# A change to a kernel

A Trainium2 kernel in raw Bass. Each change is traced through the code before it is run; then its result is given, and at the end why.

## The inputs

From the reference program:

~~~python
kernel_name = 'mk_xattn_seq_d4_seqx_r8_68c3e7'
~~~

The reference program's inputs, by name, type and shape:

~~~text
x: float32 [32, 64, 256]
ctx_2048: float32 [32, 64, 256]
mask_1x1xSxS2_fc1: float32 [1, 1, 64, 64]
mask_Bx1xSxS2_ff1: float32 [32, 1, 64, 64]
mask_BxS2_ik0: int32 [32, 64]
L0_xattn_ln1_s: float32 [256]
L0_xattn_ln1_b: float32 [256]
L0_xattn_w_qkv: float32 [256, 768]
L0_xattn_b_qkv: float32 [768]
L0_xattn_w_ao: float32 [256, 256]
L0_xattn_b_ao: float32 [256]
L0_xattn_ln2_s: float32 [256]
L0_xattn_ln2_b: float32 [256]
L0_xattn_w_q: float32 [256, 256]
L0_xattn_b_q: float32 [256]
L0_xattn_w_kv: float32 [256, 512]
L0_xattn_b_kv: float32 [512]
L0_xattn_w_co: float32 [256, 256]
L0_xattn_b_co: float32 [256]
L0_xattn_ln3_s: float32 [256]
L0_xattn_ln3_b: float32 [256]
L0_xattn_w1: float32 [256, 1024]
L0_xattn_b1: float32 [1024]
L0_xattn_w2: float32 [1024, 256]
L0_xattn_b2: float32 [256]
L1_xattn_q_w: float32 [256, 256]
L1_xattn_q_b: float32 [256]
L1_xattn_kv_w: float32 [256, 512]
L1_xattn_kv_b: float32 [512]
L1_xattn_out_w: float32 [256, 256]
L1_xattn_out_b: float32 [256]
L1_xattn_postnorm_w: float32 [256]
L1_xattn_mlp_w1: float32 [256, 1024]
L1_xattn_mlp_b1: float32 [1024]
L1_xattn_mlp_w2: float32 [1024, 256]
L1_xattn_mlp_b2: float32 [256]
L2_xattn_ln1_scale: float32 [256]
L2_xattn_ln1_offset: float32 [256]
L2_xattn_wq1: float32 [256, 2048]
L2_xattn_bq1: float32 [2048]
L2_xattn_wk1: float32 [256, 2048]
L2_xattn_bk1: float32 [2048]
L2_xattn_wv1: float32 [256, 2048]
L2_xattn_bv1: float32 [2048]
L2_xattn_wo1: float32 [2048, 256]
L2_xattn_bo1: float32 [256]
L2_xattn_bias_k1: float32 [1, 1, 16, 128]
L2_xattn_bias_v1: float32 [1, 1, 16, 128]
L2_xattn_ln2_scale: float32 [256]
L2_xattn_ln2_offset: float32 [256]
L2_xattn_wq2: float32 [256, 2048]
L2_xattn_bq2: float32 [2048]
L2_xattn_wk2: float32 [256, 2048]
L2_xattn_bk2: float32 [2048]
L2_xattn_wv2: float32 [256, 2048]
L2_xattn_bv2: float32 [2048]
L2_xattn_wo2: float32 [2048, 256]
L2_xattn_bo2: float32 [256]
L2_xattn_bias_k2: float32 [1, 1, 16, 128]
L2_xattn_bias_v2: float32 [1, 1, 16, 128]
L2_xattn_ln_mlp_scale: float32 [256]
L2_xattn_ln_mlp_offset: float32 [256]
L2_xattn_w_fc1: float32 [256, 1024]
L2_xattn_b_fc1: float32 [1024]
L2_xattn_w_fc2: float32 [1024, 256]
L2_xattn_b_fc2: float32 [256]
L3_xattn_ln1_w: float32 [256]
L3_xattn_ln1_b: float32 [256]
L3_xattn_ln2_w: float32 [256]
L3_xattn_ln2_b: float32 [256]
L3_xattn_maa_x: float32 [256]
L3_xattn_maa_w1: float32 [256, 160]
L3_xattn_maa_w2: float32 [5, 32, 256]
L3_xattn_maa_stack: float32 [5, 256]
L3_xattn_time_decay: float32 [256]
L3_xattn_decay_w1: float32 [256, 64]
L3_xattn_decay_w2: float32 [64, 256]
L3_xattn_faaaa: float32 [32, 8]
L3_xattn_Wr: float32 [256, 256]
L3_xattn_Wk: float32 [256, 256]
L3_xattn_Wv: float32 [256, 256]
L3_xattn_Wg: float32 [256, 256]
L3_xattn_Wo: float32 [256, 256]
L3_xattn_gn_w: float32 [256]
L3_xattn_gn_b: float32 [256]
L3_xattn_ffn_maa_k: float32 [256]
L3_xattn_ffn_maa_r: float32 [256]
L3_xattn_ffn_Wk: float32 [256, 256]
L3_xattn_ffn_Wr: float32 [256, 256]
L3_xattn_ffn_Wv: float32 [256, 256]
~~~

## The kernel

This version passes the check below. Parts that the changes do not touch are left out, as marked.

~~~python
import numpy as np
from contextlib import ExitStack
import concourse.bass as bass
from concourse import mybir
F32 = mybir.dt.float32
I32 = mybir.dt.int32
ALU = mybir.AluOpType
ACT = mybir.ActivationFunctionType
AX = mybir.AxisListType
BATCH, SEQ, DIM = 32, 64, 256
P = 128
PER_TILE = P // SEQ
TILES = BATCH // PER_TILE
ROUNDS = TILES // 2
DC = DIM // P
HIDDEN = 4 * DIM
HC = HIDDEN // P
HEADS, HEAD = 16, 16
PAIRS = HEADS // 2
MASKED = 10000.0
MINUS_INF = -1.0e30
# ... lines 22 to 24 left out
        self.sem, self.engine, self.per_round, self.n = sem, engine, per_round, 0
        self.loop_pass = None
    def begin(self, n=0):
        self.n = n
    def mark(self, instruction):
        self.n += 1
        return instruction.then_inc(self.sem, 1)
    def wait(self, i):
        through = i if self.loop_pass is None else self.loop_pass
        self.engine.wait_ge(self.sem, through * self.per_round + self.n)
    def check(self, ahead=0):
        n = self.n - ahead
        assert n == self.per_round, f"links per round: {n}, stated {self.per_round}"
def count(i, per_round, k):
    return i * per_round + k + 1
# ... lines 40 to 57 left out
        links.loop_pass = 0
# ... lines 59 to 104 left out
WIDE = 128
L2_VECTOR_LINKS = HEADS * 4
# ... lines 107 to 144 left out
        def sb(name, shape, dtype=F32):
            return held.enter_context(nc.sbuf_tensor("l0_" + name, shape, dtype))
# ... lines 147 to 159 left out
        pad = [sb(f"pad{s}", [P, 1]) for s in range(2)]
        minus_half = sb("minus_half", [P, 1])
        xn = [sb(f"xn{s}", [P, DIM]) for s in range(2)]
        hT = [sb(f"hT{s}", [P, DC, P]) for s in range(2)]
        cT = [sb(f"cT{s}", [P, DC, P]) for s in range(2)]
        qT = [sb(f"qT{s}", [P, DC, P]) for s in range(2)]
        kT = [sb(f"kT{s}", [P, DC, 2, P]) for s in range(2)]
        vp = [sb(f"vp{s}", [P, PER_TILE, PAIRS, 2, HEAD + 1]) for s in range(2)]
        probs = [sb(f"probs{s}", [P, 4, 2 * DC, SEQ]) for s in range(2)]
        row_max = [sb(f"row_max{s}", [P, HEADS]) for s in range(2)]
        pT = [sb(f"pT{s}", [P, PAIRS, P]) for s in range(2)]
        inv_sum = [sb(f"inv_sum{s}", [P, HEADS]) for s in range(2)]
# ... lines 172 to 177 left out
        ps_s = held.enter_context(nc.psum_tensor("l0_ps_s", [P, 4, BANK], F32))
        ps_a = [held.enter_context(nc.psum_tensor(f"l0_ps_a{s}", [P, BANK], F32)) for s in range(2)]
        ps_b = [held.enter_context(nc.psum_tensor(f"l0_ps_b{s}", [P, BANK], F32)) for s in range(2)]
        x_loaded = [sem(f"x_loaded{s}") for s in range(2)]
# ... lines 182 to 185 left out
        set_up = sem("set_up")
        scores_read = sem("scores_read")
        vector_set_up = sem("vector_set_up")
        vector_step = sem("vector_step")
# ... lines 190 to 193 left out
        hT_ready = [sem(f"hT_ready{s}") for s in range(2)]
        cT_in_psum = [sem(f"cT_in_psum{s}") for s in range(2)]
        cT_ready = [sem(f"cT_ready{s}") for s in range(2)]
        k_in_psum = [sem(f"k_in_psum{s}") for s in range(2)]
        v_in_psum = [sem(f"v_in_psum{s}") for s in range(2)]
        q_in_psum = [sem(f"q_in_psum{s}") for s in range(2)]
        q_ready = [sem(f"q_ready{s}") for s in range(2)]
        k_ready = [sem(f"k_ready{s}") for s in range(2)]
        v_ready = [sem(f"v_ready{s}") for s in range(2)]
        s_in_psum = [sem(f"s_in_psum{s}") for s in range(2)]
        s_masked = [sem(f"s_masked{s}") for s in range(2)]
        shifted = [sem(f"shifted{s}") for s in range(2)]
        p_ready = [sem(f"p_ready{s}") for s in range(2)]
        pT_in_psum = [sem(f"pT_in_psum{s}") for s in range(2)]
        pT_lo_ready = [sem(f"pT_lo_ready{s}") for s in range(2)]
        pT_hi_ready = [sem(f"pT_hi_ready{s}") for s in range(2)]
        o_in_psum = [sem(f"o_in_psum{s}") for s in range(2)]
# ... lines 211 to 219 left out
        wq = [w["l0_w_qkv"][:, :, 0:DIM], w["l0_w_q"][:, :, :]]
        wk = [w["l0_w_qkv"][:, :, DIM:2 * DIM], w["l0_w_kv"][:, :, 0:DIM]]
        wv = [w["l0_w_qkv"][:, :, 2 * DIM:3 * DIM], w["l0_w_kv"][:, :, DIM:2 * DIM]]
        wo = [w["l0_w_ao"], w["l0_w_co"]]
        w1, w2 = w["l0_w1"], w["l0_w2"]
        scale = HEAD ** -0.5
# ... lines 226 to 278 left out
            def residual(n):
                return lambda i, s: residual_with_bias(n, s, x_tile[s] if n == 0 else res[s], ("l0_b_ao", "l0_b_co", "l0_b2")[n])
# ... lines 281 to 291 left out
            def queries(i, a, s):
                act.wait_ge(q_in_psum[s], count(i, 2, a))
                for c in range(DC):
                    last = nc.scalar.activation(qT[s][:, c, :], ps_b[s][:, c * P:(c + 1) * P], ACT.Identity,
                                                bias=col(f"l0_bq{a}", c), scale=1.0)
                last.then_inc(q_ready[s], 1)
# ... lines 298 to 305 left out
            def exponentials(i, a, s):
                for half in range(2):
                    groups = probs[s][:, 2 * half:2 * half + 2]
                    act.wait_ge(shifted[s], count(i, 4, 2 * a + half))
                    nc.scalar.activation(groups, groups, ACT.Exp).then_inc(p_ready[s], 1)
            def probs_transposed(i, a, s):
                act.wait_ge(pT_in_psum[s], count(i, 4, 2 * a))
                nc.scalar.activation(pT[s][:, 0:PAIRS // 2, :], ps_a[s][:].rearrange("k (h q) -> k h q", q=P),
                                     ACT.Copy).then_inc(pT_lo_ready[s], 1)
# ... lines 315 to 381 left out
                def maxima(scores, tops):
                    links.mark(nc.vector.tensor_reduce(tops, scores, AX.X, ALU.max))
# ... lines 384 to 395 left out
            def probs_transposed(i, a, s):
                dve.wait_ge(pT_in_psum[s], count(i, 4, 2 * a + 1))
                nc.vector.tensor_copy(pT[s][:, PAIRS // 2:, :], ps_b[s][:].rearrange("k (h q) -> k h q", q=P)
                                      ).then_inc(pT_hi_ready[s], 1)
# ... lines 400 to 440 left out
            def context(i, s):
                pe.wait_ge(c_loaded[s], count(i, 1, 0) * 16)
                for c in range(DC):
                    last = nc.tensor.transpose(ps_b[s][:, c * P:(c + 1) * P], c_tile[s][:, c * P:(c + 1) * P], ident)
                last.then_inc(cT_in_psum[s], 1)
# ... lines 446 to 544 left out
def resampler_layer(nc, x_in, ctx, key_mask, x_out, w, col, row, ident, parity):
    with ExitStack() as held:
        semaphores, running = [], ExitStack()
        def sb(name, shape, dtype=F32):
            return held.enter_context(nc.sbuf_tensor("l1_" + name, shape, dtype))
# ... lines 550 to 555 left out
        bias = [sb(f"bias{s}", [P, 2 * SEQ]) for s in range(2)]
# ... lines 557 to 560 left out
        pad = [sb(f"pad{s}", [P, 1]) for s in range(2)]
# ... lines 562 to 564 left out
        hT = [sb(f"hT{s}", [P, DC, P]) for s in range(2)]
        srcT = [sb(f"srcT{s}", [P, DC, PER_TILE, 2, SEQ]) for s in range(2)]
        qT = [sb(f"qT{s}", [P, DC, P]) for s in range(2)]
        kT = [sb(f"kT{s}", [P, DC, 2, 2 * P]) for s in range(2)]
        v = [sb(f"v{s}", [P, PER_TILE, HEADS, HEAD + 1]) for s in range(2)]
        probs = [sb(f"probs{s}", [P, 4, 2 * DC, 2 * SEQ]) for s in range(2)]
        row_max = [sb(f"row_max{s}", [P, HEADS]) for s in range(2)]
        pT = [sb(f"pT{s}", [P, HEADS, P]) for s in range(2)]
        inv_sum = [sb(f"inv_sum{s}", [P, HEADS]) for s in range(2)]
# ... lines 574 to 580 left out
        ps_s = held.enter_context(nc.psum_tensor("l1_ps_s", [P, 4, BANK], F32))
        ps_a = [held.enter_context(nc.psum_tensor(f"l1_ps_a{s}", [P, BANK], F32)) for s in range(2)]
        ps_b = [held.enter_context(nc.psum_tensor(f"l1_ps_b{s}", [P, BANK], F32)) for s in range(2)]
        x_loaded = [sem(f"x_loaded{s}") for s in range(2)]
# ... lines 585 to 587 left out
        set_up = sem("set_up")
        scores_read = sem("scores_read")
        vector_step = sem("vector_step")
# ... lines 591 to 594 left out
        hT_ready = [sem(f"hT_ready{s}") for s in range(2)]
# ... lines 596 to 598 left out
        cT_ready = [sem(f"cT_ready{s}") for s in range(2)]
        k_in_psum = [sem(f"k_in_psum{s}") for s in range(2)]
        q_in_psum = [sem(f"q_in_psum{s}") for s in range(2)]
        v_in_psum = [sem(f"v_in_psum{s}") for s in range(2)]
        q_ready = [sem(f"q_ready{s}") for s in range(2)]
        k_ready = [sem(f"k_ready{s}") for s in range(2)]
        v_ready = [sem(f"v_ready{s}") for s in range(2)]
        s_in_psum = [sem(f"s_in_psum{s}") for s in range(2)]
# ... lines 607 to 609 left out
        p_ready = [sem(f"p_ready{s}") for s in range(2)]
        pT_in_psum = [sem(f"pT_in_psum{s}") for s in range(2)]
        pT_lo_ready = [sem(f"pT_lo_ready{s}") for s in range(2)]
        pT_hi_ready = [sem(f"pT_hi_ready{s}") for s in range(2)]
        o_in_psum = [sem(f"o_in_psum{s}") for s in range(2)]
# ... lines 615 to 624 left out
        wq, wk, wv, wo = w["l1_q_w"], w["l1_k_w"], w["l1_v_w"], w["l1_out_w"]
        w1, w2 = w["l1_mlp_w1"], w["l1_mlp_w2"]
        scale = 1.0 / HEAD
# ... lines 628 to 691 left out
            def queries(i, s):
                act.wait_ge(q_in_psum[s], count(i, 1, 0))
                for c in range(DC):
                    last = nc.scalar.activation(qT[s][:, c, :], ps_b[s][:, c * P:(c + 1) * P], ACT.Identity,
                                                bias=col("l1_bq", c), scale=1.0)
                last.then_inc(q_ready[s], 1)
            def values(i, s):
                act.wait_ge(v_in_psum[s], count(i, 1, 0))
                nc.scalar.activation(v[s][:, :, :, 0:HEAD].rearrange("k b h d -> k (b h) d"),
                                     ps_b[s][:].rearrange("k (m d) -> k m d", d=HEAD), ACT.Copy).then_inc(v_ready[s], 1)
            def exponentials(i, s):
                for half in range(2):
                    groups = probs[s][:, 2 * half:2 * half + 2]
                    act.wait_ge(shifted[s], count(i, 2, half))
                    nc.scalar.activation(groups, groups, ACT.Exp).then_inc(p_ready[s], 1)
            def probs_transposed(i, s):
                for half in range(2):
                    act.wait_ge(pT_in_psum[s], count(i, 4, 2 * half))
                    nc.scalar.activation(pT[s][:, 8 * half:8 * half + 4, :], ps_a[s][:].rearrange("k (h q) -> k h q", q=P),
                                         ACT.Copy).then_inc(pT_lo_ready[s], 1)
# ... lines 712 to 778 left out
            def probs_transposed(i, s):
                for half in range(2):
                    dve.wait_ge(pT_in_psum[s], count(i, 4, 2 * half + 1))
                    nc.vector.tensor_copy(pT[s][:, 8 * half + 4:8 * half + 8, :], ps_b[s][:].rearrange("k (h q) -> k h q", q=P)
                                          ).then_inc(pT_hi_ready[s], 1)
# ... lines 784 to 807 left out
        def _(pe):
# ... lines 809 to 819 left out
            def context(i, s):
                pe.wait_ge(c_loaded[s], count(i, 1, 0) * 16)
                for c in range(DC):
                    last = nc.tensor.transpose(ps_b[s][:, c * P:(c + 1) * P], c_tile[s][:, c * P:(c + 1) * P], ident)
                last.then_inc(cT_in_psum[s], 1)
# ... lines 825 to 886 left out
            def project_out(i, s):
                pe.wait_ge(aT_ready[s], count(i, 1, 0))
                for k in range(DC):
                    last = nc.tensor.matmul(ps_a[s][:, 0:DIM], aT[s][:, k, :], wo[:, k, :],
                                            start=(k == 0), stop=(k == DC - 1))
                last.then_inc(y_in_psum[s], 1)
# ... lines 893 to 915 left out
class Normed:
    def __init__(self, nc, sb, sem, x_tile, ps_x, scale_of, bias_of, ident):
        self.nc, self.x_tile, self.ps_x, self.scale_of, self.bias_of, self.ident = nc, x_tile, ps_x, scale_of, bias_of, ident
        self.stats = [sb(f"stats{u}", [P, 6]) for u in range(2)]
        self.pad = [sb(f"pad{u}", [P, 1]) for u in range(2)]
# ... lines 921 to 925 left out
        self.hT = sb("hT", [P, DC, 2 * P])
        self.x_loaded = sem("x_loaded")
# ... lines 928 to 931 left out
        self.xT_in_psum = sem("xT_in_psum")
        self.hT_ready = sem("hT_ready")
    def variances(self, dve, r):
        nc = self.nc
        dve.wait_ge(self.x_loaded, count(r, 1, 0) * 16)
        for u in range(2):
            nc.vector.bn_stats(self.stats[u][:], self.x_tile[:, u, :]).then_inc(self.norm_step, 1)
        for u in range(2):
            dve.wait_ge(self.norm_step, count(r, 4, u))
            nc.vector.memset(self.pad[u][:], 0.0)
            nc.vector.bn_aggr(self.mean_var[u][:], self.stats[u][:]).then_inc(self.norm_step, 1)
        for u in range(2):
            dve.wait_ge(self.norm_step, count(r, 4, 2 + u))
            nc.vector.tensor_scalar(self.var_eps[u][:], self.mean_var[u][:, 1:2], LN_EPS, None, ALU.add
                                    ).then_inc(self.var_ready, 1)
    def inverse_deviations(self, pool, r):
        for u in range(2):
            pool.wait_ge(self.var_ready, count(r, 2, u))
            self.nc.gpsimd.tensor_tensor(self.rstd[u][:], self.var_eps[u][:], self.minus_half[:], ALU.pow
                                         ).then_inc(self.rstd_ready, 1)
    def normalised(self, dve, r):
        for u in range(2):
            dve.wait_ge(self.rstd_ready, count(r, 2, u))
            self.nc.vector.tensor_scalar(self.xn[:, u, :], self.x_tile[:, u, :], self.mean_var[u][:, 0:1], self.rstd[u][:],
                                         ALU.subtract, ALU.mult).then_inc(self.xn_ready, 1)
    def transposed(self, pe, r):
        for u in range(2):
            pe.wait_ge(self.xn_ready, count(r, 2, u))
            for c in range(DC):
                last = self.nc.tensor.transpose(self.ps_x[:, (c * 2 + u) * P:(c * 2 + u + 1) * P],
                                                self.xn[:, u, c * P:(c + 1) * P], self.ident)
        last.then_inc(self.xT_in_psum, 1)
    def scaled(self, act, r):
        act.wait_ge(self.xT_in_psum, count(r, 1, 0))
        for c in range(DC):
            last = self.nc.scalar.activation(self.hT[:, c, :], self.ps_x[:, c * 2 * P:(c + 1) * 2 * P], ACT.Identity,
                                             bias=self.bias_of(c), scale=self.scale_of(c))
        last.then_inc(self.hT_ready, 1)
def wide_attention(nc, a, x_in, ctx, x_out, w, col, row, ident, prefetch=None):
    with ExitStack() as held:
        semaphores, running = [], ExitStack()
        def sb(name, shape, dtype=F32):
            return held.enter_context(nc.sbuf_tensor(f"l2a{a}_" + name, shape, dtype))
        def sem(name):
            semaphores.append(held.enter_context(nc.semaphore(f"l2a{a}_" + name)))
            return semaphores[-1]
# ... lines 978 to 984 stand in the diff
        x_tile = sb("x_tile", [P, 2, DIM])
# ... lines 986 to 1009 stand in the diff
        x_loaded, c_loaded, stored = norm.x_loaded, sem("c_loaded"), sem("stored")
        set_up = sem("set_up")
        gap_ready = sem("gap_ready")
        folded_in_psum = sem("folded_in_psum")
        folded_ready = sem("folded_ready")
        vector_step = sem("vector_step")
        cT_in_psum = sem("cT_in_psum")
        cT_ready = sem("cT_ready")
        q_in_psum, q_ready = sem("q_in_psum"), sem("q_ready")
        k_in_psum, k_ready = sem("k_in_psum"), sem("k_ready")
        learned_key_ready = sem("learned_key_ready")
        v_in_psum, v_ready = sem("v_in_psum"), sem("v_ready")
        s_in_psum = sem("s_in_psum")
        shift_ready = sem("shift_ready")
        exp_ready = sem("exp_ready")
        p_ready = sem("p_ready")
        learned_ready = sem("learned_ready")
        pT_in_psum, pT_ready = sem("pT_in_psum"), sem("pT_ready")
        o_in_psum, o_ready = sem("o_in_psum"), sem("o_ready")
        learnedT_in_psum, learnedT_ready = sem("learnedT_in_psum"), sem("learnedT_ready")
        y_in_psum = sem("y_in_psum")
        y_ready = sem("y_ready")
        sums_read = sem("sums_read")
# ... lines 1033 to 1048 stand in the diff
            sp.dma_start(c_tile[:], rows_of(ctx, 0)).then_inc(c_loaded, 16)
            sp.dma_start(x_tile[:], rows_of(x_in, 0)).then_inc(x_loaded, 16)
            sp.sem_inc(stored, 16)
            if prefetch:
                prefetch(sp)
            with sp.Fori(0, ROUNDS - 1) as i:
                sp.wait_ge(cT_in_psum, count(i, 1, 0))
                sp.nop()
                sp.dma_start(c_tile[:], rows_of(ctx, i * ROUND + ROUND)).then_inc(c_loaded, 16)
                sp.wait_ge(res_b_ready, count(i, 2, 1))
                sp.wait_ge(norm.xn_ready, count(i, 2, 1))
                sp.nop()
                sp.dma_start(x_tile[:], rows_of(x_in, i * ROUND + ROUND)).then_inc(x_loaded, 16)
                sp.wait_ge(y_ready, count(i, 2, 1))
                sp.nop()
                sp.dma_start(rows_of(x_out, i * ROUND), y_out[:]).then_inc(stored, 16)
            sp.wait_ge(y_ready, 2 * ROUNDS)
            sp.dma_start(rows_of(x_out, (ROUNDS - 1) * ROUND), y_out[:]).then_inc(stored, 16)
            sp.wait_ge(stored, 16 * (ROUNDS + 1))
        @block.gpsimd
        def _(pool):
# ... lines 1070 to 1180 stand in the diff
                dve.wait_ge(stored, (i + 1) * 16)
                for u in range(2):
                    last = nc.vector.tensor_tensor(y_out[:, u, :], ps_y[:, u * DIM:(u + 1) * DIM], res_b[:, u, :], ALU.add)
# ... lines 1184 to 1208 stand in the diff
            nc.vector.tensor_tensor(gap_columns[:, 0:(HEADS - 1) * (ONES + 2) + 1:ONES + 2], bias_v, bv, ALU.subtract
                                    ).then_inc(gap_ready, 1)
            nc.vector.tensor_copy(gap_columns[:, ONES:HEADS * (ONES + 1):ONES + 1], bv).then_inc(gap_ready, 1)
# ... lines 1212 to 1223 stand in the diff
                pe.wait_ge(c_loaded, count(r, 1, 0) * 16)
                for c in range(DC):
                    for u in range(2):
# ... lines 1227 to 1325 stand in the diff
    with ExitStack() as held:
        semaphores, running = [], ExitStack()
        def sb(name, shape, dtype=F32):
            return held.enter_context(nc.sbuf_tensor("l2m_" + name, shape, dtype))
# ... lines 1330 to 1332 left out
        ROUND = 2 * P
        x_tile = sb("x_tile", [P, 2, DIM])
        res_b = sb("res_b", [P, 2, DIM])
        hidT = sb("hidT", [P, HC, ROUND])
        y_out = sb("y_out", [P, 2, DIM])
        ps_hid = [held.enter_context(nc.psum_tensor(f"l2m_ps_hid{j}", [P, BANK], F32)) for j in range(4)]
        ps_y, ps_x = (held.enter_context(nc.psum_tensor("l2m_ps_" + n, [P, BANK], F32)) for n in "yx")
        norm = Normed(nc, sb, sem, x_tile, ps_x, lambda c: col("l2_ln2_s", c), lambda c: col("l2_ln2_b", c), ident)
        x_loaded, stored = norm.x_loaded, sem("stored")
        set_up = sem("set_up")
# ... lines 1343 to 1346 left out
        sums_read = sem("sums_read")
        def rows_of(dram, first):
            return dram[bass.ds(first, ROUND), :].rearrange("(u p) d -> p u d", p=P)
        def rounds(engine, body):
            with engine.Fori(0, ROUNDS - 1) as i:
                body(i, True)
            body(ROUNDS - 1, False)
        block = running.enter_context(nc.Block())
        @block.sync
        def _(sp):
            sp.dma_start(x_tile[:], rows_of(x_in, 0)).then_inc(x_loaded, 16)
# ... lines 1358 to 1360 left out
            with sp.Fori(0, ROUNDS - 1) as i:
                sp.wait_ge(res_b_ready, count(i, 2, 1))
                sp.wait_ge(norm.xn_ready, count(i, 2, 1))
                sp.nop()
                sp.dma_start(x_tile[:], rows_of(x_in, i * ROUND + ROUND)).then_inc(x_loaded, 16)
                sp.wait_ge(y_ready, count(i, 2, 1))
                sp.nop()
                sp.dma_start(rows_of(x_out, i * ROUND), y_out[:]).then_inc(stored, 16)
            sp.wait_ge(y_ready, 2 * ROUNDS)
            sp.dma_start(rows_of(x_out, (ROUNDS - 1) * ROUND), y_out[:]).then_inc(stored, 16)
            sp.wait_ge(stored, 16 * (ROUNDS + 1))
        @block.gpsimd
        def _(pool):
            nc.gpsimd.memset(norm.minus_half[:], -0.5).then_inc(set_up, 1)
            pool.wait_ge(set_up, 1)
            norm.inverse_deviations(pool, 0)
            def body(i, more):
                pool.wait_ge(sums_read, count(i, 1, 0))
# ... lines 1379 to 1384 left out
        def _(act):
            def body(i, more):
                for j in range(4):
                    act.wait_ge(hid_in_psum, count(i, 4, j))
                    for c in range(2):
                        last = nc.scalar.activation(hidT[:, 2 * j + c, :], ps_hid[j][:, c * ROUND:(c + 1) * ROUND], ACT.Gelu,
                                                    bias=col("l2_b_fc1", 2 * j + c), scale=1.0)
# ... lines 1392 to 1397 left out
        def _(dve):
            def add_residual(i):
# ... lines 1400 to 1407 left out
            def body(i, more):
# ... lines 1409 to 1443 left out
def recurrent_layer(nc, x_in, ctx, x_out, w, col, ident, select, head_of):
    with ExitStack() as held:
        semaphores, running = [], ExitStack()
        def sb(name, shape, dtype=F32):
            return [held.enter_context(nc.sbuf_tensor(f"l3_{name}{s}", shape, dtype)) for s in range(2)]
# ... lines 1449 to 1453 left out
        NB = PER_TILE
# ... lines 1455 to 1460 left out
        pad = sb("pad", [P, 1])
# ... lines 1462 to 1475 left out
        kT, vT, rT, gT = (sb(n, [P, DC, P]) for n in ("kT", "vT", "rT", "gT"))
# ... lines 1477 to 1491 left out
        x_loaded, rows_loaded, state_loaded, stored = (both(n) for n in ("x_loaded", "rows_loaded", "state_loaded", "stored"))
        set_up = sem("set_up")
        vector_step = sem("vector_step")
# ... lines 1495 to 1497 left out
        xT_in_psum, xnT_ready = both("xT_in_psum"), both("xnT_ready")
# ... lines 1499 to 1503 left out
        k_in_psum, k_ready = both("k_in_psum"), both("k_ready")
        v_in_psum, v_ready = both("v_in_psum"), both("v_ready")
# ... lines 1506 to 1527 left out
        one = lambda i: count(i, 1, 0)
# ... lines 1529 to 1885 left out
            def attended(i, s):
                pe.wait_ge(att_ready[s], one(i))
                transposed(banks[s][2], att[s]).then_inc(attT_in_psum[s], 1)
            def project_out(i, s):
                pe.wait_ge(gated_ready[s], one(i))
                tokens_out(banks[s][3], w["l3_Wo"], gated[s]).then_inc(y_in_psum[s], 1)
# ... lines 1892 to 1909 left out
def program(nc, dram, x_out, layers=(0, 1, 2, 3)):
    with ExitStack() as held:
        def sb(name, shape):
            return held.enter_context(nc.sbuf_tensor(name, shape, F32))
        cols = sb("cols", [P, NCOLS])
        rows = sb("rows", [P, NROWS * DIM])
        ident = sb("ident", [P, P])
# ... lines 1917 to 1920 left out
        col = lambda name, c, n=1: cols[:, COL_AT[name] + c:COL_AT[name] + c + n]
# ... lines 1922 to 2016 left out
    for weights in LAYER_WEIGHTS:
# ... lines 2018 to 2035 left out
~~~

## The check

Each version is built for the chip and then run in the instruction-level simulator with its race detector on. The run must end, and the outputs must be finite and agree with the reference within bounds. A version can fail by a data race, a semaphore race, a deadlock, NaN or inf, wrong values, a read of memory that it has not written, or a refusal by the build. The simulator fills memory that was never written with NaN and refuses most reads of bytes that still belong to an earlier tile.

## Change 1, to the kernel above

~~~diff
--- before.py
+++ after.py
@@ -978,7 +978,9 @@
         def bank(name):
             return held.enter_context(nc.psum_tensor(f"l2a{a}_ps_" + name, [P, BANK], F32))
         ROUND = 2 * P
-        KEYS = P + 1
+        NU, NB = 2, PER_TILE
+        PAIR = HEADS // 2
+        KEYS = SEQ + 1
         ONES = 2 * HEADS
         scale = WIDE ** -0.5
         wq, wk, wv, wo = (w[f"l2_{n}{a + 1}"] for n in ("wq", "wk", "wv", "wo"))
@@ -986,24 +988,23 @@
         c_tile = sb("c_tile", [P, 2, DIM])
         one = sb("one", [P, 1])
         cT = sb("cT", [P, DC, ROUND])
-        qT = sb("qT", [P, ROUND])
-        kT = sb("kT", [P, 2, KEYS])
-        v = [[sb(f"v{g}{u}", [P, 4 * WIDE]) for u in range(2)] for g in range(2)]
-        other_sequence = sb("other_sequence", [P, KEYS])
-        probs = [sb(f"probs{u}", [P, KEYS]) for u in range(2)]
-        pad = [sb(f"carrier{u}", [P, 1]) for u in range(2)]
-        row_max = [sb(f"row_max{u}", [P, 1]) for u in range(2)]
-        shift = [sb(f"shift{u}", [P, 1]) for u in range(2)]
-        row_sum = [sb(f"row_sum{u}", [P, 1]) for u in range(2)]
-        inv_sum = [sb(f"inv_sum{u}", [P, 1]) for u in range(2)]
-        learned = [sb(f"learned{u}", [P, P]) for u in range(2)]
-        learnedT = sb("learnedT", [P, 2, P])
-        pT = sb("pT", [P, 2, P])
-        oT = sb("oT", [P, 2, P])
+        qT = sb("qT", [P, 2, ROUND])
+        kT = sb("kT", [P, 2, NB * NU, KEYS])
+        v = [[sb(f"v{g}{b}", [P, 4 * WIDE]) for b in range(NB)] for g in range(2)]
+        exps = sb("exps", [P, 2 * NU, KEYS])
+        probs = sb("probs", [P, 2 * NU, SEQ])
+        row_max = sb("row_max", [P, 2 * NU])
+        shift = sb("shift", [P, 2 * NU])
+        row_sum = sb("row_sum", [P, 2 * NU])
+        inv_sum = sb("inv_sum", [P, 2 * NU])
+        learned = sb("learned", [P, NU, P])
+        learnedT = sb("learnedT", [P, NU, P])
+        pT = sb("pT", [P, 2 * NB, NU, SEQ])
+        oT = sb("oT", [P, 2, NU, NB, SEQ])
         res_b = sb("res_b", [P, 2, DIM])
         y_out = sb("y_out", [P, 2, DIM])
         value_gap = sb("value_gap", [P, HEADS, ONES + 1])
-        gap_out = sb("gap_out", [ONES + 1, DIM])
+        gap_out = sb("gap_out", [P, DIM])
         ps_q, ps_k, ps_v, ps_s, ps_p, ps_o, ps_y, ps_x = (bank(n) for n in "qkvspoyx")
         norm = Normed(nc, sb, sem, x_tile, ps_x, lambda c: col(f"l2_ln{a}_s", c), lambda c: col(f"l2_ln{a}_b", c), ident)
         hT = norm.hT
@@ -1033,16 +1034,29 @@
         res_b_ready = sem("res_b_ready")
         def rows_of(dram, first):
             return dram[bass.ds(first, ROUND), :].rearrange("(u p) d -> p u d", p=P)
-        def per_head(i, h):
-            return count(i, HEADS, h)
-        def per_head_tile(i, h, u):
-            return count(i, 2 * HEADS, h * 2 + u)
-        def value_event(i, g, u):
-            return count(i, 8, g * 2 + u)
-        def rounds(engine, body):
+        def per_pair(i, p):
+            return count(i, PAIR, p)
+        def value_event(i, g, b):
+            return count(i, 2 * 4, g * 2 + b)
+        def slots(engine, slot, end):
+            def body(i, more):
+                def pair(p):
+                    if p < PAIR:
+                        return i, p
+                    return (i + 1, p - PAIR) if more else None
+                for j in range(PAIR):
+                    slot(i, j, pair(j + 2), pair(j + 1), (i, j), more)
+                end(i, more)
+            slot(0, -2, (0, 0), None, None, True)
+            slot(0, -1, (0, 1), (0, 0), None, True)
             with engine.Fori(0, ROUNDS - 1) as i:
                 body(i, True)
             body(ROUNDS - 1, False)
+        def value_block(i, j, more):
+            g, b = divmod(j + 3, 2)
+            if g < 4:
+                return i, g, b
+            return (i + 1, g - 4, b) if more else None
         block = running.enter_context(nc.Block())
         @block.sync
         def _(sp):
@@ -1070,111 +1084,119 @@
             nc.gpsimd.memset(norm.minus_half[:], -0.5).then_inc(set_up, 1)
             nc.gpsimd.memset(one[:], 1.0).then_inc(set_up, 1)
             nc.gpsimd.memset(value_gap[:], 0.0).then_inc(set_up, 1)
-            nc.gpsimd.memset(other_sequence[:], 0.0).then_inc(set_up, 1)
-            for u in range(2):
-                nc.gpsimd.memset(learned[u][:], 0.0).then_inc(set_up, 1)
+            nc.gpsimd.memset(gap_out[:], 0.0).then_inc(set_up, 1)
+            nc.gpsimd.memset(learned[:], 0.0).then_inc(set_up, 1)
+            nc.gpsimd.memset(pT[:], 0.0).then_inc(set_up, 1)
             pool.wait_ge(set_up, 6)
-            for b in range(2):
-                nc.gpsimd.memset(other_sequence[b * SEQ:(b + 1) * SEQ, (1 - b) * SEQ:(2 - b) * SEQ], MINUS_INF).then_inc(set_up, 1)
-            pool.wait_ge(set_up, 8)
-            for u in range(2):
-                nc.gpsimd.memset(learned[u][:, ONES:ONES + 1], 1.0).then_inc(set_up, 1)
-            pool.wait_ge(set_up, 10)
+            nc.gpsimd.memset(learned[:, :, ONES:ONES + 1], 1.0).then_inc(set_up, 1)
+            pool.wait_ge(set_up, 7)
             norm.inverse_deviations(pool, 0)
-            def learned_key(i, h):
-                pool.wait_ge(k_in_psum, per_head(i, h))
-                nc.gpsimd.tensor_tensor(kT[:, :, P:KEYS], col(f"l2_bias_k{a + 1}", h).unsqueeze(1).to_broadcast([P, 2, 1]),
-                                        one[:].unsqueeze(1).to_broadcast([P, 2, 1]), ALU.mult).then_inc(learned_key_ready, 1)
-            def learned_probability(i, h):
-                for u in range(2):
-                    pool.wait_ge(p_ready, per_head_tile(i, h, u))
-                    if h == 0:
-                        pool.wait_ge(sums_read, count(i, 1, 0))
-                    nc.gpsimd.tensor_tensor(learned[u][:, h:h + 1], probs[u][:, P:KEYS], one[:], ALU.mult).then_inc(learned_ready, 1)
-            def body(i, more):
+            def learned_key(i, p):
+                pool.wait_ge(k_in_psum, per_pair(i, p))
+                nc.gpsimd.tensor_tensor(kT[:, :, :, SEQ], col(f"l2_bias_k{a + 1}", 2 * p, 2).unsqueeze(2).to_broadcast([P, 2, NB * NU]),
+                                        one[:].unsqueeze(1).to_broadcast([P, 2, NB * NU]), ALU.mult).then_inc(learned_key_ready, 1)
+            def learned_probability(i, p):
+                pool.wait_ge(exp_ready, count(i, 4 * PAIR, 4 * p + 3))
+                pool.wait_ge(p_ready, per_pair(i, p))
+                if p == 0:
+                    pool.wait_ge(sums_read, count(i, 1, 0))
+                nc.gpsimd.tensor_tensor(learned[:, :, 2 * p:2 * p + 2].rearrange("q u h -> q h u"),
+                                        exps[:, :, SEQ].rearrange("q (h u) -> q h u", u=NU),
+                                        inv_sum[:].rearrange("q (h u) -> q h u", u=NU), ALU.mult).then_inc(learned_ready, 1)
+            def residual(i):
                 pool.wait_ge(sums_read, count(i, 1, 0))
+                pool.wait_ge(x_loaded, count(i, 1, 0) * 16)
                 for u in range(2):
                     nc.gpsimd.tensor_tensor(res_b[:, u, :], x_tile[:, u, :], row[f"l2_bo{a + 1}"], ALU.add).then_inc(res_b_ready, 1)
-                for h in range(HEADS + 1):
-                    if h < HEADS:
-                        learned_key(i, h)
-                    if h > 0:
-                        learned_probability(i, h - 1)
-                    if h == HEADS // 2 and more:
-                        norm.inverse_deviations(pool, i + 1)
-            rounds(pool, body)
+            def slot(i, j, made, attended, projected, more):
+                if j == 0:
+                    residual(i)
+                if made:
+                    learned_key(*made)
+                    learned_probability(*made)
+                if j == 3 and more:
+                    norm.inverse_deviations(pool, i + 1)
+            slots(pool, slot, lambda i, more: None)
         @block.scalar
         def _(act):
-            def queries(i, h):
-                act.wait_ge(q_in_psum, per_head(i, h))
-                nc.scalar.activation(qT[:], ps_q[:, 0:ROUND], ACT.Identity, bias=col(f"l2_bq{a + 1}", h), scale=1.0
-                                     ).then_inc(q_ready, 1)
-            def values(i, g, u):
-                act.wait_ge(v_in_psum, value_event(i, g, u))
-                nc.scalar.activation(v[g % 2][u][:], ps_v[:], ACT.Copy).then_inc(v_ready, 1)
-            def exponentials(i, h):
-                for u in range(2):
-                    act.wait_ge(shift_ready, per_head_tile(i, h, u))
-                    nc.scalar.activation(probs[u][:], probs[u][:], ACT.Exp, bias=shift[u][:], scale=scale,
-                                         accum_out=row_sum[u][:]).then_inc(exp_ready, 1)
-            def attended(i, h):
-                act.wait_ge(o_in_psum, per_head(i, h))
-                nc.scalar.activation(oT[:].rearrange("d u q -> d (u q)"), ps_o[:, 0:ROUND], ACT.Copy).then_inc(o_ready, 1)
+            def queries(i, p):
+                act.wait_ge(q_in_psum, per_pair(i, p))
+                for n in range(2):
+                    last = nc.scalar.activation(qT[:, n, :], ps_q[:, n * ROUND:(n + 1) * ROUND], ACT.Identity,
+                                                bias=col(f"l2_bq{a + 1}", 2 * p + n), scale=1.0)
+                last.then_inc(q_ready, 1)
+            def values(i, g, b):
+                act.wait_ge(v_in_psum, value_event(i, g, b))
+                nc.scalar.activation(v[g % 2][b][:], ps_v[:], ACT.Copy).then_inc(v_ready, 1)
+            def exponentials(i, p):
+                act.wait_ge(shift_ready, per_pair(i, p))
+                for m in range(2 * NU):
+                    nc.scalar.activation(exps[:, m, :], ps_s[:, m * KEYS:(m + 1) * KEYS], ACT.Exp, bias=shift[:, m:m + 1], scale=scale,
+                                         accum_out=row_sum[:, m:m + 1]).then_inc(exp_ready, 1)
+            def attended_out(i, p):
+                act.wait_ge(o_in_psum, per_pair(i, p))
+                for n in range(2):
+                    last = nc.scalar.activation(oT[:, n], ps_o[:, n * ROUND:(n + 1) * ROUND].rearrange("d (b u q) -> d u b q", b=NB, u=NU),
+                                                ACT.Copy)
+                last.then_inc(o_ready, 1)
             def learned_transposed(i):
                 act.wait_ge(learnedT_in_psum, count(i, 1, 0))
-                nc.scalar.activation(learnedT[:].rearrange("h u q -> h (u q)"), ps_k[:, 0:ROUND], ACT.Copy
+                nc.scalar.activation(learnedT[:].rearrange("h u q -> h (u q)"), ps_p[:, ROUND:2 * ROUND], ACT.Copy
                                      ).then_inc(learnedT_ready, 1)
-            def body(i, more):
-                for h in range(HEADS + 1):
-                    if h > 0:
-                        exponentials(i, h - 1)
-                    if h < HEADS:
-                        queries(i, h)
-                        g, r = divmod(h, 4)
-                        if r % 2 and g < 3:
-                            values(i, g + 1, r // 2)
-                    elif more:
-                        norm.scaled(act, i + 1)
-                    if h > 0:
-                        attended(i, h - 1)
-                learned_transposed(i)
-                if more:
-                    for u in range(2):
-                        values(i + 1, 0, u)
+            def slot(i, j, made, attended, projected, more):
+                if made:
+                    queries(*made)
+                if j == 5 and more:
+                    norm.scaled(act, i + 1)
+                if made:
+                    exponentials(*made)
+                if attended:
+                    attended_out(*attended)
+                if j == PAIR - 1:
+                    learned_transposed(i)
+                block_of = value_block(i, j, more)
+                if block_of:
+                    values(*block_of)
             norm.scaled(act, 0)
-            for u in range(2):
-                values(0, 0, u)
-            rounds(act, body)
+            values(0, 0, 0)
+            slots(act, slot, lambda i, more: None)
         @block.vector
         def _(dve):
-            links = Links(vector_step, dve, L2_VECTOR_LINKS)
+            links = Links(vector_step, dve, 2 * PAIR)
             def context(r):
                 dve.wait_ge(cT_in_psum, count(r, 1, 0))
-                nc.vector.tensor_copy(cT[:].rearrange("f c t -> f (c t)"), ps_v[:]).then_inc(cT_ready, 1)
-            def keys(i, h):
-                dve.wait_ge(k_in_psum, per_head(i, h))
-                nc.vector.tensor_scalar(kT[:, :, 0:P], ps_k[:, 0:ROUND].rearrange("d (u k) -> d u k", u=2),
-                                        col(f"l2_bk{a + 1}", h), None, ALU.add).then_inc(k_ready, 1)
-            def maxima(i, h):
-                dve.wait_ge(s_in_psum, per_head(i, h))
-                if h > 0:
-                    dve.wait_ge(learned_ready, per_head_tile(i, h - 1, 1))
-                for u in range(2):
-                    nc.vector.memset(pad[u][:], 0.0)
-                    links.mark(nc.vector.tensor_tensor_reduce(
-                        out=probs[u][:], in0=ps_s[:, u * KEYS:(u + 1) * KEYS], in1=other_sequence[:], scale=1.0,
-                        scalar=MINUS_INF, op0=ALU.add, op1=ALU.max, accum_out=row_max[u][:]))
-                    links.wait(i)
-                    nc.vector.tensor_scalar(shift[u][:], row_max[u][:], -scale, None, ALU.mult).then_inc(shift_ready, 1)
-            def normalise(i, h):
-                for u in range(2):
-                    dve.wait_ge(exp_ready, per_head_tile(i, h, u))
-                    links.mark(nc.vector.reciprocal(inv_sum[u][:], row_sum[u][:]))
-                    links.wait(i)
-                    nc.vector.tensor_scalar(probs[u][:], probs[u][:], inv_sum[u][:], None, ALU.mult).then_inc(p_ready, 1)
-            def probs_transposed(i, h):
-                dve.wait_ge(pT_in_psum, per_head(i, h))
-                nc.vector.tensor_copy(pT[:].rearrange("k u q -> k (u q)"), ps_p[:, 0:ROUND]).then_inc(pT_ready, 1)
+                for c in range(DC):
+                    last = nc.vector.tensor_copy(cT[:, c, :].rearrange("f (b u t) -> f u b t", b=NB, u=NU),
+                                                 ps_v[:, c * ROUND:(c + 1) * ROUND].rearrange("f (u b t) -> f u b t", b=NB, u=NU))
+                last.then_inc(cT_ready, 1)
+            def keys(i, p):
+                dve.wait_ge(k_in_psum, per_pair(i, p))
+                for n in range(2):
+                    last = nc.vector.tensor_scalar(kT[:, n, :, 0:SEQ], ps_k[:, n * ROUND:(n + 1) * ROUND].rearrange("d (m k) -> d m k", k=SEQ),
+                                                   col(f"l2_bk{a + 1}", 2 * p + n), None, ALU.add)
+                last.then_inc(k_ready, 1)
+            def maxima(i, p):
+                dve.wait_ge(s_in_psum, per_pair(i, p))
+                before = (i, p - 1) if p else (i - 1, PAIR - 1)
+                links.begin(2 * p)
+                links.mark(nc.vector.tensor_reduce(row_max[:], ps_s[:, 0:2 * NU * KEYS].rearrange("q (m k) -> q m k", k=KEYS), AX.X, ALU.max))
+                links.wait(i)
+                if p or not isinstance(i, int) or i:
+                    dve.wait_ge(learned_ready, per_pair(*before))
+                nc.vector.tensor_scalar(shift[:], row_max[:], -scale, None, ALU.mult).then_inc(shift_ready, 1)
+            def normalise(i, p):
+                dve.wait_ge(exp_ready, count(i, 4 * PAIR, 4 * p + 3))
+                links.begin(2 * p + 1)
+                links.mark(nc.vector.reciprocal(inv_sum[:], row_sum[:]))
+                links.wait(i)
+                nc.vector.tensor_tensor(probs[:], exps[:, :, 0:SEQ], inv_sum[:].unsqueeze(2).to_broadcast([P, 2 * NU, SEQ]), ALU.mult
+                                        ).then_inc(p_ready, 1)
+            def probs_transposed(i, p):
+                dve.wait_ge(pT_in_psum, per_pair(i, p))
+                for u in range(NU):
+                    half = slice(u * SEQ, (u + 1) * SEQ)
+                    last = nc.vector.tensor_copy(pT[half, :, u, :], ps_p[half, 0:ROUND].rearrange("k (m q) -> k m q", q=SEQ))
+                last.then_inc(pT_ready, 1)
             def add_residual(i):
                 dve.wait_ge(y_in_psum, count(i, 1, 0))
                 dve.wait_ge(res_b_ready, count(i, 2, 1))
@@ -1184,25 +1206,21 @@
                     last.then_inc(y_ready, 1)
                 dve.wait_ge(y_ready, count(i, 2, 1))
                 dve.sem_inc(sums_read, 1)
-            def body(i, more):
-                links.begin()
-                for h in range(HEADS + 1):
-                    if h > 0:
-                        maxima(i, h - 1)
-                    if h == HEADS and more:
-                        context(i + 1)
-                    if h > 0:
-                        normalise(i, h - 1)
-                    if h < HEADS:
-                        keys(i, h)
-                    if h > 0:
-                        probs_transposed(i, h - 1)
-                    if h == HEADS // 2 - 1 and more:
-                        dve.wait_ge(norm.xT_in_psum, count(i, 1, 0))
-                        norm.variances(dve, i + 1)
-                    if h == HEADS // 2 + 1 and more:
-                        norm.normalised(dve, i + 1)
-                add_residual(i)
+            def slot(i, j, made, attended, projected, more):
+                if made:
+                    keys(*made)
+                if j == 5 and more:
+                    context(i + 1)
+                if attended:
+                    probs_transposed(*attended)
+                if made:
+                    maxima(*made)
+                    normalise(*made)
+                if j == 2 and more:
+                    dve.wait_ge(norm.xT_in_psum, count(i, 1, 0))
+                    norm.variances(dve, i + 1)
+                if j == 3 and more:
+                    norm.normalised(dve, i + 1)
             dve.wait_ge(set_up, 3)
             gap_columns = value_gap[:].rearrange("p h m -> p (h m)")
             bias_v, bv = (col(f"l2_bias_v{a + 1}", 0, HEADS), col(f"l2_bv{a + 1}", 0, HEADS))
@@ -1212,12 +1230,12 @@
             norm.variances(dve, 0)
             norm.normalised(dve, 0)
             context(0)
-            dve.wait_ge(set_up, 10)
+            dve.wait_ge(set_up, 7)
             dve.wait_ge(folded_in_psum, 1)
-            nc.vector.tensor_copy(gap_out[:], ps_y[0:ONES + 1, 0:DIM]).then_inc(folded_ready, 1)
+            nc.vector.tensor_copy(gap_out[0:ONES + 1, :], ps_y[0:ONES + 1, 0:DIM]).then_inc(folded_ready, 1)
+            dve.wait_ge(folded_ready, 1)
             dve.sem_inc(sums_read, 1)
-            rounds(dve, body)
-            links.check()
+            slots(dve, slot, lambda i, more: add_residual(i))
         @block.tensor
         def _(pe):
             def context(r):
@@ -1227,99 +1245,101 @@
                         last = nc.tensor.transpose(ps_v[:, c * ROUND + u * P:c * ROUND + (u + 1) * P],
                                                    c_tile[:, u, c * P:(c + 1) * P], ident)
                 last.then_inc(cT_in_psum, 1)
-            def project(ps, weights, h, moving, ready):
-                for k in range(DC):
-                    last = nc.tensor.matmul(ps[:, 0:ROUND], weights[:, k, h * WIDE:(h + 1) * WIDE], moving[:, k, :],
-                                            start=(k == 0), stop=(k == DC - 1))
+            def project(ps, weights, p, moving, ready):
+                for n in range(2):
+                    h = 2 * p + n
+                    for k in range(DC):
+                        last = nc.tensor.matmul(ps[:, n * ROUND:(n + 1) * ROUND], weights[:, k, h * WIDE:(h + 1) * WIDE], moving[:, k, :],
+                                                start=(k == 0), stop=(k == DC - 1))
                 last.then_inc(ready, 1)
-            def values(i, g, u):
-                if g == 0 and u == 0:
+            def values(i, g, b):
+                if (g, b) == (0, 0):
                     pe.wait_ge(cT_ready, count(i, 1, 0))
                 else:
-                    pe.wait_ge(v_ready, value_event(i, g, u) - 1)
+                    pe.wait_ge(v_ready, value_event(i, g, b) - 1)
                 for k in range(DC):
-                    last = nc.tensor.matmul(ps_v[:], cT[:, k, u * P:(u + 1) * P],
+                    last = nc.tensor.matmul(ps_v[:], cT[:, k, b * P:(b + 1) * P],
                                             wv[:, k, g * 4 * WIDE:(g + 1) * 4 * WIDE],
                                             start=(k == 0), stop=(k == DC - 1))
                 last.then_inc(v_in_psum, 1)
-            def scores(i, h):
-                pe.wait_ge(q_ready, per_head(i, h))
-                pe.wait_ge(k_ready, per_head(i, h))
-                pe.wait_ge(learned_key_ready, per_head(i, h))
+            def scores(i, p):
+                pe.wait_ge(q_ready, per_pair(i, p))
+                pe.wait_ge(k_ready, per_pair(i, p))
+                pe.wait_ge(learned_key_ready, per_pair(i, p))
+                for n in range(2):
+                    for u in range(NU):
+                        m = n * NU + u
+                        for b in range(NB):
+                            last = nc.tensor.matmul(ps_s[b * SEQ:(b + 1) * SEQ, m * KEYS:(m + 1) * KEYS],
+                                                    qT[:, n, u * P + b * SEQ:u * P + (b + 1) * SEQ], kT[:, n, b * NU + u, :],
+                                                    start=True, stop=True)
+                last.then_inc(s_in_psum, 1)
+            def transpose_probs(i, p):
+                pe.wait_ge(p_ready, per_pair(i, p))
+                for n in range(2):
+                    last = nc.tensor.transpose(ps_p[:, n * P:(n + 1) * P], probs[:, n * NU:(n + 1) * NU, :].rearrange("q u k -> q (u k)"), ident)
+                last.then_inc(pT_in_psum, 1)
+            def attend(i, p):
+                g, first = divmod(2 * p, 4)
+                pe.wait_ge(pT_ready, per_pair(i, p))
+                if first == 0:
+                    pe.wait_ge(v_ready, value_event(i, g, 1))
+                for n in range(2):
+                    for b in range(NB):
+                        last = nc.tensor.matmul(ps_o[:, n * ROUND + b * P:n * ROUND + (b + 1) * P],
+                                                v[g % 2][b][:, (first + n) * WIDE:(first + n + 1) * WIDE],
+                                                pT[:, n * NB + b].rearrange("k u q -> k (u q)"), start=True, stop=True)
+                last.then_inc(o_in_psum, 1)
+            def project_out(i, p):
+                if p == 0:
+                    pe.wait_ge(sums_read, count(i, 1, 0))
+                pe.wait_ge(o_ready, per_pair(i, p))
+                for n in range(2):
+                    for u in range(NU):
+                        nc.tensor.matmul(ps_y[:, u * DIM:(u + 1) * DIM], oT[:, n, u].rearrange("d b q -> d (b q)"), wo[:, 2 * p + n, :],
+                                         start=(p == 0 and n == 0 and u == 0), stop=False, skip_group_check=True)
+            def learned_value(i):
+                pe.wait_ge(learned_ready, per_pair(i, PAIR - 1))
                 for u in range(2):
-                    last = nc.tensor.matmul(ps_s[:, u * KEYS:(u + 1) * KEYS], qT[:, u * P:(u + 1) * P], kT[:, u, :],
-                                            start=True, stop=True)
-                last.then_inc(s_in_psum, 1)
-            def transpose_probs(i, h):
-                for u in range(2):
-                    pe.wait_ge(p_ready, per_head_tile(i, h, u))
-                    last = nc.tensor.transpose(ps_p[:, u * P:(u + 1) * P], probs[u][:, 0:P], ident)
-                last.then_inc(pT_in_psum, 1)
-            def attend(i, h):
-                g, r = divmod(h, 4)
-                pe.wait_ge(pT_ready, per_head(i, h))
-                if r == 0:
-                    pe.wait_ge(v_ready, value_event(i, g, 1))
-                for u in range(2):
-                    last = nc.tensor.matmul(ps_o[:, u * P:(u + 1) * P], v[g % 2][u][:, r * WIDE:(r + 1) * WIDE],
-                                            pT[:, u, :], start=True, stop=True)
-                last.then_inc(o_in_psum, 1)
-            def project_out(i, h):
-                if h == 0:
-                    pe.wait_ge(sums_read, count(i, 1, 0))
-                pe.wait_ge(o_ready, per_head(i, h))
-                for u in range(2):
-                    nc.tensor.matmul(ps_y[:, u * DIM:(u + 1) * DIM], oT[:, u, :], wo[:, h, :],
-                                     start=(h == 0 and u == 0), stop=False, skip_group_check=True)
-            def learned_value(i):
-                pe.wait_ge(learned_ready, per_head_tile(i, HEADS - 1, 1))
-                for u in range(2):
-                    last = nc.tensor.transpose(ps_k[:, u * P:(u + 1) * P], learned[u][:], ident)
+                    last = nc.tensor.transpose(ps_p[:, ROUND + u * P:ROUND + (u + 1) * P], learned[:, u, :], ident)
                 last.then_inc(learnedT_in_psum, 1)
             def add_learned_value(i):
                 pe.wait_ge(learnedT_ready, count(i, 1, 0))
                 for u in range(2):
-                    last = nc.tensor.matmul(ps_y[:, u * DIM:(u + 1) * DIM], learnedT[0:ONES + 1, u, :], gap_out[:],
+                    last = nc.tensor.matmul(ps_y[:, u * DIM:(u + 1) * DIM], learnedT[:, u, :], gap_out[:],
                                             start=False, stop=True, skip_group_check=True)
                 last.then_inc(y_in_psum, 1)
-            def body(i, more):
-                pe.wait_ge(norm.hT_ready, count(i, 1, 0))
-                for h in range(HEADS):
-                    project(ps_k, wk, h, cT, k_in_psum)
-                    project(ps_q, wq, h, hT, q_in_psum)
-                    if h >= 1:
-                        transpose_probs(i, h - 1)
-                    if h >= 2:
-                        project_out(i, h - 2)
-                    g, r = divmod(h, 4)
-                    if r % 2 and g < 3:
-                        values(i, g + 1, r // 2)
-                    scores(i, h)
-                    if h >= 1:
-                        attend(i, h - 1)
-                if more:
+            def slot(i, j, made, attended, projected, more):
+                if made:
+                    if made[1] == 0:
+                        pe.wait_ge(norm.hT_ready, count(made[0], 1, 0))
+                    project(ps_k, wk, made[1], cT, k_in_psum)
+                    project(ps_q, wq, made[1], hT, q_in_psum)
+                if j == 5 and more:
                     context(i + 1)
                     norm.transposed(pe, i + 1)
-                project_out(i, HEADS - 2)
-                transpose_probs(i, HEADS - 1)
-                if more:
-                    values(i + 1, 0, 0)
-                attend(i, HEADS - 1)
-                learned_value(i)
-                if more:
-                    values(i + 1, 0, 1)
-                project_out(i, HEADS - 1)
-                add_learned_value(i)
+                if attended:
+                    transpose_probs(*attended)
+                if projected:
+                    project_out(*projected)
+                if made:
+                    scores(*made)
+                if attended:
+                    attend(*attended)
+                if j == PAIR - 1:
+                    learned_value(i)
+                block_of = value_block(i, j, more)
+                if block_of:
+                    values(*block_of)
             pe.wait_ge(gap_ready, 2)
             for h in range(HEADS):
                 last = nc.tensor.matmul(ps_y[0:ONES + 1, 0:DIM], value_gap[:, h, :], wo[:, h, :], start=(h == 0), stop=(h == HEADS - 1))
             last.then_inc(folded_in_psum, 1)
             context(0)
             norm.transposed(pe, 0)
-            for u in range(2):
-                values(0, 0, u)
+            values(0, 0, 0)
             pe.wait_ge(folded_ready, 1)
-            rounds(pe, body)
+            slots(pe, slot, lambda i, more: add_learned_value(i))
         running.close()
         cleared(nc, semaphores)
 def wide_mlp(nc, x_in, x_out, w, col, row, ident, prefetch=None):
~~~

### Trace

1. The hunks in diff order.
- Names and tiles: `KEYS` goes from 129 to 65. `qT`, `kT`, `pT`, `oT` gain a head-pair axis, `exps` is new, and `other_sequence` goes.
- Helpers: `per_pair`, `value_event(i, g, b)`, `slots`, `value_block`.
- Pool: set-up memsets (semaphore `set_up` to 7), `learned_key`, `learned_probability`, `residual`, `slot`.
- Scalar: pairs of heads; exponentials read `ps_s`; `learned_transposed` reads `ps_p[:, 256:512]`.
- Vector: `Links` with 16 marks per round, new `maxima`, `normalise`, `context`, `slot`.
- Tensor: paired projections, 64-row scores, and `context(i + 1)` moved into slot `j == 5`.

2. Constants: `P` 128, `SEQ` 64, `PER_TILE` 2, `TILES` 16, `ROUNDS` 8, `PAIR` 8. `slots` runs `j = -2`, `-1`, then 0 to 7 per round. At `j`, made is pair `j + 2`, attended is `j + 1`, projected is `j`. At `j` = 6 and 7 made is `(i + 1, 0)` and `(i + 1, 1)`.

3. Shapes and operands. `ps_s` holds 4 × 65 = 260 fp32 columns in a 512-column bank. The b = 1 scores start at partition 64 with 64 rows, a legal column tile. `start=True` on each is harmless, since the Trainium skill's PSUM page states that it clears bits and not data and each product is finished in one matmul. `ps_q`, `ps_k` and `ps_v` fill 512 columns. Pool operands are all in SBUF. Access patterns have at most four dimensions. The private buffers grow by about 5 KiB per partition, and the total cannot be formed from the printed lines.

4. First writes. Are off-diagonal `pT` blocks written? `nc.gpsimd.memset(pT[:], 0.0)` covers them, and Vector passes `dve.wait_ge(set_up, 7)` before its copies. `learned` and `gap_out` are zeroed too; the `gap_out` copy follows the same wait. Six increments precede `wait_ge(set_up, 6)`, and the ones-column memset makes seven. Closed.

5. Score chain for pair p against p + 1. Can `scores(p + 1)` overwrite `ps_s` while Scalar reads it? In that slot `transpose_probs(p)` comes first and waits for `p_ready(p)`, which follows all four `exp_ready` increments. Can `exponentials(p + 1)` overwrite `exps` before Pool reads column 64? `maxima(p + 1)` waits `learned_ready` of p before raising `shift_ready`. That wait covers `inv_sum` as well. `Links` values: the reduce of pair p in round i waits for 16i + 2p + 1, the reciprocal for 16i + 2p + 2. These agree with 16 marks per round. Closed.

6. Transposes. `attend(p)` waits for `pT_ready(p)` before the next transpose reuses `ps_p[:, 0:256]`. At `j == 7` `learned_value` uses the upper half after `attend`, and `add_learned_value` waits for `learnedT_ready` before another write of that bank. No bank clash there.

7. `v` slots. `value_block` gives (0, 1) at j = -2, (1, 0) at -1, (1, 1) at 0, (2, 0) at 1, (3, 0) at 3, (3, 1) at 4, (i + 1, 0, 0) at 5. Group 2 overwrites `v[0]` at j = 1 and 2, after pair 1 was attended at j = 0. The Scalar copy waits for `v_in_psum`, issued later on Tensor, and matmuls complete in program order. Closed for SBUF.

8. The bank `ps_v`. Every `values` except (0, 0) waits `v_ready, value_event(i, g, b) - 1`, so the previous copy is out. `values(i, 0, 0)` waits for `cT_ready` instead. What guards `context`, which also writes `ps_v`? Its only wait is `pe.wait_ge(c_loaded, count(r, 1, 0) * 16)`, and then `nc.tensor.transpose(ps_v[:, ...])` follows.

9. Round 0 by hand. At j = 4 Tensor ends with `values(0, 3, 1)`: `value_event(0, 3, 1)` = 8, so it waits `v_ready` ≥ 7, fills `ps_v` and raises `v_in_psum` to 8. Scalar's copy `activation(v[1][1][:], ps_v[:], ACT.Copy)` comes last in its slot 4 and raises `v_ready` to 8. At j = 5 Tensor runs the two `project` calls for pair 7, then `context(1)`.

10. Does any wait between them imply `v_ready` ≥ 8? The projections wait for nothing. `scores(0, 6)` waited for `q_ready` of pair 6, but Scalar does `queries(6)` before the copy. `attend(0, 5)` waits only for `pT_ready`, as pair 5 has `first == 2`. The wait `pe.wait_ge(v_ready, value_event(i, g, 1))` for group 3 belongs to `attend(0, 6)`, later in slot 5 than `context`. `c_loaded` for round 1 depends on `cT_in_psum` of round 0, long past. So the transposes write the bank with nothing ordering them after Scalar's read. Scalar must still run four exponentials of pair 6 and `attended_out(5)` before this copy, so overlap or overwriting is plausible. The PSUM page warns that Tensor write and Scalar read of one bank and quadrant are not arbitrated. This is a data race in `ps_v`.

11. Remaining places: the round boundary. Pool at j = 6 calls `learned_probability(1, 0)`, which waits `sums_read` ≥ count(1, 1, 0) = 2. Set-up supplies 1; the second comes from `add_residual(0)`, which Vector runs only in `end`, after slot 7.

12. Vector's slot 7 has made (1, 1). `maxima(1, 1)` waits for `s_in_psum`; Tensor's `scores(1, 1)` waits for `learned_key_ready` of (1, 1). Pool reaches that only after `learned_probability(1, 0)`. Even with scores done, Vector would wait for `learned_ready` ≥ 9, also held by Pool. The cycle Pool, Tensor, Vector, Pool closes on every schedule, in round 0 at slot 7.

13. `cT` reuse closes: `values(1, 0, 0)` at j = 5 waits for `cT_ready` before the next key projection. `hT` closes through `xT_in_psum`, which follows the last query projection.

14. Two faults stand. The unordered `ps_v` write is met at slot 5 of round 0, and the deadlock is certain but met at slot 7. With the race detector active during the run, the missing order is expected to be reported before the machine stops. The deadlock is the second reading, should the race go unreported until the end.

Verdict before the run: it fails with a data race (chance of passing: 2 in 100).

### Result

The version failed with a data race.

~~~text
PsumBankConflict: PSUM bank conflict (core 0): Activation READ(l2a0_ps_v) and the earlier PE WRITE(l2a0_ps_v) both use PSUM bank 2, partitions 0-31, and nothing orders them: the earlier instruction is PE instruction #4411 and engine Activation is only synchronized with PE instructions through #4400.
Prior Instruction I-4186 :  PE Matmult out=[dt.float32@l2a0_ps_v_set+256:[[512, 128], [1, 128]]] in=[dt.float32@ident_set:[[128, 128], [1, 128]], dt.float32@l2a0_c_tile_set+128:[[512, 128], [1, 128]]] start_tensor_calc=True stop_tensor_calc=True is_transpose=True tile_size=(128, 128) tile_position=(0, 0) 
Current Instruction I-3327 : ACT Activation wait:S[l2a0_v_in_psum]>=R[Activation_tmp_3324] out=[dt.float32@l2a0_v11_set:[[512, 128], [1, 512]]] in=[dt.float32@l2a0_ps_v_set:[[512, 128], [1, 512]], 0, 1, 0] func=ActivationFunctionType.Copy  update:S[l2a0_v_ready]++1
~~~

## Trying a fix

Steps 8 to 10 found it: PE's `context` transpose into `l2a0_ps_v`+256 (#4411) is unordered with Activation's copy into `l2a0_v11`, synchronized only through #4400. `context` needs `v_ready` of block (3, 1). The cycle of steps 11 and 12 needs `learned` drained one slot earlier.

~~~diff
--- before.py
+++ after.py
@@ -1099,6 +1099,6 @@
                 pool.wait_ge(exp_ready, count(i, 4 * PAIR, 4 * p + 3))
                 pool.wait_ge(p_ready, per_pair(i, p))
-                if p == 0:
-                    pool.wait_ge(sums_read, count(i, 1, 0))
+                if p == 0 and (not isinstance(i, int) or i):
+                    pool.wait_ge(learnedT_in_psum, count(i, 1, 0) - 1)
                 nc.gpsimd.tensor_tensor(learned[:, :, 2 * p:2 * p + 2].rearrange("q u h -> q h u"),
                                         exps[:, :, SEQ].rearrange("q (h u) -> q h u", u=NU),
@@ -1153,5 +1153,5 @@
                 if attended:
                     attended_out(*attended)
-                if j == PAIR - 1:
+                if j == PAIR - 2:
                     learned_transposed(i)
                 block_of = value_block(i, j, more)
@@ -1317,6 +1317,9 @@
                     project(ps_q, wq, made[1], hT, q_in_psum)
                 if j == 5 and more:
+                    pe.wait_ge(v_ready, value_event(i, 3, 1))
                     context(i + 1)
                     norm.transposed(pe, i + 1)
+                if j == PAIR - 1:
+                    pe.wait_ge(learnedT_ready, count(i, 1, 0))
                 if attended:
                     transpose_probs(*attended)
@@ -1327,5 +1330,5 @@
                 if attended:
                     attend(*attended)
-                if j == PAIR - 1:
+                if j == PAIR - 2:
                     learned_value(i)
                 block_of = value_block(i, j, more)
~~~

`v_ready` at 8i + 8 follows Scalar's slot 4 copy, which needs nothing from Tensor's slot 5. At slot 6 `learned_value` needs only pair 7, which Pool finished at slot 5, so `learnedT_in_psum` frees Pool without `add_residual`. The `learnedT_ready` wait keeps slot 7's transposes off `ps_p` during Scalar's read. The moved drain brings new cross-engine waits, and code after the first stop is untested, so wrong values remain possible; the counts traced make passing likely. Chance of passing: 83 in 100.

The patched version passed the check.

The run shows that the two added Tensor waits, the changed Pool wait and the earlier drain of `learned` together pass the check; the patched version was not run on a chip. The patch cures the race and the deadlock. No hunk was tested alone, so the deadlock part rests on recounting.

## Why change 1 failed

Engines are ordered only by semaphores; the Trainium skill's PSUM page adds that a Tensor write against a Scalar read of one bank and quadrant is not arbitrated. The race could do harm in a run on a chip, depending on timing: a collision, or values overwritten by transposes before Scalar copies them. Before the change, `context` followed the head loop, and `attend` of head 12 had already waited for `v_ready` of `value_event(i, g, 1)` with g = 3.

The trace in hindsight. Steps 8 to 10 decided the result. The deadlock of steps 11 and 12 recounts correctly (`sums_read` ≥ 2, `learned_ready` ≥ 9) but was not run: the race ended the run first. The patched version does not have it. Pool waits for `learnedT_in_psum` of the round before, which slot 6 now supplies ahead of the slot that would block, and the added `learnedT_ready` wait guards `ps_p`. The space sum in step 3 could not be formed from the printed lines; the build's success settles it.

To carry over. When a producer into a shared PSUM bank is moved earlier in a software pipeline, check that some wait ahead of it still covers the last access of that bank and quadrant by every other engine. Check also that an end-of-round semaphore is not now awaited by work on which raising it depends.
